# A change to a kernel

A Trainium2 kernel in raw Bass. Each change is traced through the code before it is run; then its result is given, and at the end why.

## The inputs

From the reference program:

~~~python
kernel_name = 'mk_adaln_d2_jaxref_r8_e6a54d'
~~~

The reference program's inputs, by name, type and shape:

~~~text
L0_attn_x: float32 [8, 512, 128]
L0_attn_W_qkv: float32 [128, 384]
L0_attn_b_qkv: float32 [384]
L0_attn_W_out: float32 [128, 128]
L0_attn_b_out: float32 [128]
L0_ffn_gate_w: float32 [8, 128]
L0_ffn_rms_w: float32 [128]
L0_ffn_W1: float32 [8, 352, 128]
L0_ffn_W2: float32 [8, 352, 128]
L0_ffn_W3: float32 [8, 128, 352]
L0_c: float32 [8, 128]
L0_wmod: float32 [128, 768]
L1_attn_Wq: float32 [128, 128]
L1_attn_bq: float32 [128]
L1_attn_Wk: float32 [128, 128]
L1_attn_bk: float32 [128]
L1_attn_Wv: float32 [128, 1024]
L1_attn_bv: float32 [1024]
L1_attn_gamma: float32 [128]
L1_attn_beta: float32 [128]
L1_ffn_w_gate: float32 [352, 128]
L1_ffn_w_up: float32 [352, 128]
L1_ffn_w_down: float32 [128, 352]
L1_c: float32 [8, 128]
L1_wmod: float32 [128, 768]
~~~

## The kernel

This version passes the check below. Parts that the changes do not touch are left out, as marked.

~~~python
import math
from contextlib import ExitStack
import concourse.bass as bass
from concourse import mybir
F32 = mybir.dt.float32
BF16 = mybir.dt.bfloat16
U32 = mybir.dt.uint32
ALU = mybir.AluOpType
ACT = mybir.ActivationFunctionType
AX = mybir.AxisListType
P = 128
B, S, D = 8, 512, 128
TB = S // P
E, DE = 8, 352
# ... lines 15 to 17 left out
BANK = 512
class Attention:
    def __init__(self, heads, causal):
        self.heads, self.causal = heads, causal
        self.dk = D // heads
        pairs = [(i, j) for i in range(3) for j in range(3)]
        self.pairs = pairs if 9 * self.dk <= 96 else [p for p in pairs if sum(p) <= 2]
        self.prows = len(self.pairs) * self.dk
        self.arows = 6 if causal else 0
        self.krows = self.prows + self.arows
        self.rows = self.krows + 3
        self.groups = heads // 4
        if causal:
            self.stiles = [[(h, 3, 0)] for h in range(4)]
            self.stiles += [[(h, 2, 0), (h, 0, 384)] for h in range(4)]
            self.stiles += [[(h, 1, 0), (h + 1, 1, 256)] for h in (0, 2)]
            self.units = [[(h, 0, 0), (h, 1, 512), (h, 3, 896)] for h in range(4)]
            self.units += [[(h, 2, 256 * h) for h in range(4)]]
        else:
            self.stiles = [[(h, q, 0)] for h in range(4) for q in range(TB)]
            self.units = [[(h, 2 * k, 0), (h, 2 * k + 1, 512)] for k in range(2) for h in range(4)]
        self.place = {(h, k): (u, c) for u, unit in enumerate(self.units) for h, k, c in unit}
    def keys(self, q):
        return P * (q + 1) if self.causal else S
# ... lines 42 to 121 stand in the diff
    def carry(self, tick):
        self.engine.tensor_copy(tick[:, 0:1], tick[:, 1:2])
    def then(self, instruction):
        self.n += 1
        instruction.then_inc(self.semaphore, 1)
        self.engine.wait_ge(self.semaphore, self.base + self.n)
def spread(row, blocks=TB):
    return row.unsqueeze(1).broadcast_to([P, blocks, row.shape[-1]])
def moments(nc, steps, stats, mv, source, tick):
    for t in range(TB):
        last = nc.vector.bn_stats(stats[:, t, :], source(t))
    steps.then(last)
    steps.carry(tick)
    for t in range(TB):
        last = nc.vector.bn_aggr(mv[:, t, :], stats[:, t, :])
    steps.then(last)
def modulation_phase(nc, res, layer, half):
    mods, silu_c, wmod, banks = res["mods"], res["silu_c"], res["wmod"], res["banks"]
    with ExitStack() as ctx:
# ... lines 141 to 144 left out
        def _(pe):
# ... lines 146 to 151 left out
        def _(dve):
# ... lines 153 to 156 left out
            steps.then(nc.vector.tensor_scalar(res["sign"][:, :, :], banks[:, :, 2 * D:3 * D], -1.0, None,
                                               ALU.mult))
            steps.then(nc.vector.scalar_tensor_tensor(mods[:, :, 2, :], banks[:, :, 2 * D:3 * D], 0.25,
                                                      res["sign"][:, :, :], ALU.max, ALU.max))
            steps.then(nc.vector.tensor_scalar(res["sign"][:, :, :], banks[:, :, 2 * D:3 * D], 0.0, 2.0,
                                               ALU.is_ge, ALU.mult))
# ... lines 163 to 172 stand in the diff
    scratch, ident, identb = res["scratch"], res["ident"], res["identb"]
    st = banks[:, 0:4, :].rearrange("p (n a) c -> p n (a c)", a=2)
    sc = banks[:, 4:6, :]
    pv = banks[:, 6, :]
    misc = banks[:, 7, :]
    with ExitStack() as ctx:
        def sb(n, shape, dt=F32):
            return ctx.enter_context(nc.sbuf_tensor(f"{name}_{n}", shape, dt))
        def sem(n):
            return ctx.enter_context(nc.semaphore(f"{name}_{n}"))
        stats = sb("stats", [P, TB, 6])
        mv = sb("mv", [P, TB, 2])
        rstd = sb("rstd", [P, TB])
        hn = sb("hn", [P, TB, D])
        hT = sb("hT", [P, S])
        proj = sb("proj", [P, 2, S])
        rest = sb("rest", [P, 2, S])
        parts = sb("parts", [P, 2, 3, S], BF16)
        negmax = sb("negmax", [P, 4, TB])
        mrest = sb("mrest", [16, P])
        mparts = sb("mparts", [16, 3, P], BF16)
        ot = sb("ot", [P, S])
        rec = sb("rec", [P, 16])
        attn = sb("attn", [P, TB, D])
        aT = sb("aT", [P, S])
        chain = sem("chain")
# ... lines 199 to 205 stand in the diff
        st_ready, p_ready = sem("st_ready"), sem("p_ready")
        pv_ready, ot_ready = sem("pv_ready"), sem("ot_ready")
        rec_ready, out_chain = sem("rec_ready"), sem("out_chain")
        block = ctx.enter_context(nc.Block())
        def nth(kind, task):
            n, at, k = task
# ... lines 212 to 248 stand in the diff
                        sp.dma_start(dst.rearrange("p h (q t) -> p (h q) t", q=TB), mparts[:, i, :])\
                            .then_inc(mrows_ready, 16)
# ... lines 251 to 279 stand in the diff
        def _(act):
            def do(n, at, k):
                if n == "HT":
                    act.wait_ge(misc_ready, nth("misc", (n, at, k)))
                    if att.causal:
                        nc.scalar.activation(hT[:, :], misc, ACT.Copy).then_inc(misc_read, 1)
                    else:
                        nc.scalar.activation(hT[:, :], misc, ACT.Identity, bias=w["beta"][:, 0:1],
                                             scale=w["gamma"][:, 0:1]).then_inc(misc_read, 1)
# ... lines 289 to 297 stand in the diff
                    wait(act, pv_ready, at.value(lambda b: TB * (G * b + g - 1)))
                    nc.scalar.activation(pt[:, g % 2, u, :], st[:, (NU * g + u) % 2, :], ACT.Exp)\
# ... lines 300 to 306 stand in the diff
                    nc.scalar.activation(aT[:, :], misc, ACT.Copy).then_inc(misc_read, 1)
# ... lines 308 to 335 stand in the diff
                    for t in range(TB):
                        last = nc.vector.tensor_tensor(
                            vaug[:, at.odd, t, 0:H, 0:dk],
                            misc[:, t * D:(t + 1) * D].rearrange("p (h d) -> p h d", d=dk),
                            w["bv"][:, :].rearrange("p (h d) -> p h d", d=dk), ALU.add)
                    last.then_inc(misc_read, 1)
                if n == "S":
# ... lines 343 to 349 stand in the diff
                        last = nc.vector.tensor_reduce(negmax[:, h:h + 2, q],
                                                       bank.rearrange("p (h k) -> p h k", h=2),
                                                       AX.X, ALU.max, negate=True)
                    else:
                        for h, q, c in cuts:
                            last = nc.vector.tensor_reduce(negmax[:, h, q:q + 1],
                                                           bank[:, c:c + att.keys(q)],
                                                           AX.X, ALU.max, negate=True)
                    last.then_inc(s_read, 1)
                if n == "M":
                    dve.wait_ge(misc_ready, nth("misc", (n, at, k)))
                    wait(dve, mrows_ready, at.value(lambda b: 48 * (G * b + k)))
                    done = at.value(lambda b: 2 * (G * b + k))
                    nc.vector.tensor_copy(mparts[:, 0, :], misc[0:16, 0:P]).then_inc(mchain, 1)
                    dve.wait_ge(mchain, done + 1)
                    nc.vector.tensor_tensor(mrest[:, :], misc[0:16, 0:P], mparts[:, 0, :],
                                            ALU.subtract).then_inc(misc_read, 1)
                    dve.wait_ge(misc_read, nth("misc", (n, at, k)))
                    nc.vector.tensor_copy(mparts[:, 1, :], mrest[:, :]).then_inc(mchain, 1)
                    dve.wait_ge(mchain, done + 2)
                    nc.vector.tensor_tensor(mparts[:, 2, :], mrest[:, :], mparts[:, 1, :],
                                            ALU.subtract).then_inc(mparts_ready, 1)
                if n == "OT":
                    dve.wait_ge(misc_ready, nth("misc", (n, at, k)))
# ... lines 374 to 381 left out
                    nc.vector.reciprocal(r, o[:, :, :, dk]).then_inc(rec_ready, 1)
                    dve.wait_ge(rec_ready, at.value(lambda b: G * b + k + 1))
                    nc.vector.tensor_tensor(dst.rearrange("p q (h d) -> p q h d", d=dk),
                                            o[:, :, :, 0:dk],
                                            r.unsqueeze(3).broadcast_to(list(r.shape) + [dk]),
                                            ALU.mult).then_inc(misc_read, 1)
                if n == "P2":
                    steps = Steps(dve, out_chain, at.value(lambda b: (3 if att.causal else 2) * b))
                    if att.causal:
                        dve.wait_ge(misc_ready, nth("misc", (n, at, k)))
                        nc.vector.tensor_tensor(attn[:, :, :], misc.rearrange("p (t d) -> p t d", t=TB),
                                                spread(w["bo"][:, :]), ALU.add).then_inc(misc_read, 1)
                    dve.wait_ge(misc_read, nth("misc", ("P2" if att.causal else "OT", at,
# ... lines 395 to 403 left out
        def _(pe):
            def turn(n, at, k):
                wait(pe, misc_read, at.value(lambda b: order.nth["misc", (n, b, k)] - 1))
            def do(n, at, k):
                odd = at.odd
                if n == "HT":
                    pe.wait_ge(hn_ready, at.value(lambda b: LN * (b + 1)))
# ... lines 411 to 413 left out
                    last.then_inc(misc_ready, 1)
                if n in ("Q", "K"):
                    turn(n, at, k)
                    s = int(n == "K")
                    nc.tensor.matmul(misc, w["wqk"][:, s * D:(s + 1) * D], hT[:, :],
                                     start=True, stop=True).then_inc(misc_ready, 1)
                if n == "V":
                    turn(n, at, k)
                    for t in range(TB):
                        last = nc.tensor.matmul(misc[:, t * D:(t + 1) * D], hT[:, t * P:(t + 1) * P],
                                                w["wv"], start=True, stop=True)
                    last.then_inc(misc_ready, 1)
# ... lines 426 to 432 stand in the diff
                        end = c + att.keys(q)
                        last = nc.tensor.matmul(bank[:, c:end],
                                                qs[0:att.krows, odd, 4 * g + h, q * P:(q + 1) * P],
                                                ks[0:att.krows, odd, 4 * g + h, 0:att.keys(q)],
                                                start=True, stop=not att.causal)
                        if att.causal:
                            last = nc.tensor.matmul(bank[:, end - P:end], identb[:, :], res["mask"][:, 0, :],
                                                    start=False, stop=True)
                    last.then_inc(s_ready, 1)
                if n == "M":
                    pe.wait_ge(s_read, at.value(lambda b: NS * (G * b + k + 1)))
                    turn(n, at, k)
                    nc.tensor.transpose(misc[0:16, 0:P], negmax[:, :, :].rearrange("p h q -> p (h q)"),
                                        ident[:, :]).then_inc(misc_ready, 1)
                if n == "U":
                    g, u = divmod(k, NU)
                    if u == 0:
                        pe.wait_ge(mrows_ready, at.value(lambda b: 48 * (G * b + g + 1)))
                    wait(pe, p_ready, at.value(lambda b: order.nth["U", (n, b, k)] - 2))
                    for h, kb, c in att.units[u]:
                        first = att.first_query(kb)
                        dst = st[:, (NU * g + u) % 2, c:c + S - first]
# ... lines 455 to 460 left out
                    last.then_inc(st_ready, 1)
                if n == "PV":
                    g, kb = divmod(k, TB)
                    if kb == 0:
                        pe.wait_ge(p_ready, at.value(lambda b: NU * (G * b + g + 1)))
                        wait(pe, ot_ready, group(at, g))
                    first = att.first_query(kb)
# ... lines 468 to 474 left out
                if n == "OT":
                    pe.wait_ge(ot_ready, at.value(lambda b: G * b + k + 1))
# ... lines 477 to 481 left out
                    else:
                        heads = ident[:, :].rearrange("p (t a c) -> p a t c", t=2, a=2)
# ... lines 484 to 489 left out
                    last.then_inc(misc_ready, 1)
                if n == "P1" and att.causal:
# ... lines 492 to 494 left out
                    last.then_inc(misc_ready, 1)
                if n == "P2" and att.causal:
# ... lines 497 to 500 left out
                    last.then_inc(misc_ready, 1)
            run(pe, do)
def moe_phase(nc, res):
    X, mods, banks, w, ident = res["X"], res["mods"], res["banks"], res["moe"], res["ident"]
    up, gt, down, misc = banks[:, 0:2, :], banks[:, 2:4, :], banks[:, 4:6, :], banks[:, 6, :]
    with ExitStack() as ctx:
        def sb(n, shape, dt=F32):
            return ctx.enter_context(nc.sbuf_tensor(f"moe_{n}", shape, dt))
        def sem(n):
            return ctx.enter_context(nc.semaphore(f"moe_{n}"))
        stats = sb("stats", [P, TB, 6])
        mv = sb("mv", [P, TB, 2])
        rstd = sb("rstd", [P, TB])
        hn = sb("hn", [P, TB, D])
# ... lines 515 to 524 left out
        share = sb("share", [P, 2, TB, E])
# ... lines 526 to 528 left out
        chain, out_chain = sem("chain"), sem("out_chain")
        var_ready, rstd_ready, yn_ready = sem("var_ready"), sem("rstd_ready"), sem("yn_ready")
        misc_ready, misc_read = sem("misc_ready"), sem("misc_read")
        gap_ready, half_ready, share_ready = sem("gap_ready"), sem("half_ready"), sem("share_ready")
        ug_ready, silu_ready, hid_ready = sem("ug_ready"), sem("silu_ready"), sem("hid_ready")
        down_ready, down_read = sem("down_ready"), sem("down_read")
        block = ctx.enter_context(nc.Block())
        LINKS = 16
        def run(engine, pre, expert, finish):
            pre(At(0), 0)
            pre(At(0), 1)
            def body(at):
                first, last = at.number == 0, at.number == B - 1
                for e in range(E):
                    expert(at, e)
                    if e:
                        finish(at, e - 1)
                    elif not first:
                        finish(at + -1, E - 1)
                    if e in (1, 4) and not last:
                        pre(at + 1, e // 4)
            rotate(engine, body)
            finish(At(B - 1), E - 1)
        @block.gpsimd
        def _(pool):
            def pre(at, part):
                if part == 0:
                    for r in range(2):
                        pool.wait_ge(var_ready, at.value(lambda b: 2 * b + r + 1))
                        nc.gpsimd.tensor_tensor(rstd[:, :], mv[:, :, 1], res["power"][:, 0:TB], ALU.pow)\
                            .then_inc(rstd_ready, 1)
            run(pool, pre, lambda at, e: None, lambda at, e: None)
        @block.scalar
        def _(act):
            def pre(at, part):
                if part == 0:
                    act.wait_ge(misc_ready, at.value(lambda b: 2 * b + 1))
                    wait(act, ug_ready, at.value(lambda b: 3 * E * (b - 1)))
                    nc.scalar.activation(yT[:, at.odd, :], misc, ACT.Copy).then_inc(misc_read, 1)
                else:
                    act.wait_ge(gap_ready, at.value(lambda b: b + 1))
                    nc.scalar.activation(half[:, :], gap[:, :], ACT.Tanh, scale=0.5).then_inc(half_ready, 1)
            def expert(at, e):
                for c in range(3):
                    n = 3 * e + c
                    act.wait_ge(ug_ready, at.value(lambda b: 3 * E * b + n + 1))
                    wait(act, hid_ready, at.value(lambda b: 3 * E * b + n - 1))
# ... lines 576 to 579 left out
        def _(dve):
            def pre(at, part):
# ... lines 582 to 667 left out
        def _(pe):
            def pre(at, part):
# ... lines 670 to 704 left out
class Quantizer:
    STEPS = 9
    def __init__(self, nc, sb, width, tick):
        self.nc, self.tick = nc, tick
        self.unit = sb("unit", [P, width // FP4])
        self.inverse = sb("inverse", [P, width // FP4])
        self.z = sb("z", [P, width])
        self.split = sb("split", [P, width])
        self.grid = sb("grid", [P, width])
        self.large = sb("large", [P, width], U32)
    def __call__(self, steps, out, x):
        v, width = self.nc.vector, x.shape[-1]
        n = width // FP4
        unit, inverse = self.unit[:, 0:n], self.inverse[:, 0:n]
# ... lines 719 to 723 left out
        steps.then(v.tensor_reduce(unit, blocks(x), AX.X, ALU.max, apply_absolute_value=True))
# ... lines 725 to 735 left out
def fp4_phase(nc, res, out_dram):
    X, mods, banks, w, ident = res["X"], res["mods"], res["banks"], res["fp4"], res["ident"]
    gt, up, misc = banks[:, 0:2, 0:DE], banks[:, 2:4, 0:DE], banks[:, 4, :]
    turned, down = banks[:, 5:7, :], banks[:, 7, :]
    Q = 9
    with ExitStack() as ctx:
        def sb(n, shape, dt=F32):
            return ctx.enter_context(nc.sbuf_tensor(f"fp4_{n}", shape, dt))
        def sem(n):
            return ctx.enter_context(nc.semaphore(f"fp4_{n}"))
# ... lines 746 to 748 left out
        stats = sb("stats", [P, TB, 6])
        mv = sb("mv", [P, TB, 2])
        rstd = sb("rstd", [P, TB])
        hn = sb("hn", [P, TB, D])
# ... lines 753 to 758 left out
        chain, hid_chain, out_chain = sem("chain"), sem("hid_chain"), sem("out_chain")
        var_ready, rstd_ready, xq_ready = sem("var_ready"), sem("rstd_ready"), sem("xq_ready")
        misc_ready, xT_ready = sem("misc_ready"), sem("xT_ready")
# ... lines 762 to 765 left out
        def run(engine, pre, first, second):
            pre(At(0))
            def body(at):
                first(at)
                if at.number != B - 1:
                    pre(at + 1)
                second(at)
            rotate(engine, body)
        nothing = lambda at: None
        @block.sync
        def _(sp):
# ... lines 777 to 782 left out
            sp.wait_ge(stored, 16 * B)
        @block.gpsimd
        def _(pool):
            def pre(at):
                pool.wait_ge(var_ready, at.value(lambda b: b + 1))
                nc.gpsimd.tensor_tensor(rstd[:, :], mv[:, :, 1], res["power"][:, 0:TB], ALU.pow)\
                    .then_inc(rstd_ready, 1)
            run(pool, pre, nothing, nothing)
        @block.scalar
        def _(act):
            def pre(at):
                act.wait_ge(misc_ready, at.value(lambda b: b + 1))
                wait(act, gu_ready, at.value(lambda b: TB * (b - 1)))
                nc.scalar.activation(xT[:, at.odd, :], misc, ACT.Copy).then_inc(xT_ready, 1)
            def first(at):
                for t in range(TB):
                    act.wait_ge(gu_ready, at.value(lambda b: TB * b + t + 1))
                    wait(act, hid_ready, at.value(lambda b: TB * b + t - 1))
                    nc.scalar.activation(silu[:, t % 2, :], gt[:, t % 2, :], ACT.Silu).then_inc(silu_ready, 1)
            def second(at):
                for t in range(TB):
                    act.wait_ge(turned_ready, at.value(lambda b: TB * b + t + 1))
                    wait(act, down_ready, at.value(lambda b: TB * b + t - 1))
# ... lines 806 to 811 left out
        def _(dve):
# ... lines 813 to 823 left out
            def pre(at):
                steps = Steps(dve, chain, at.value(lambda b: (5 + Q) * b))
                moments(nc, steps, stats, mv, lambda t: X[:, at.index, t, :], res["tick"])
                nc.vector.tensor_scalar(mv[:, :, 1], mv[:, :, 1], 1e-5, None, ALU.add).then_inc(var_ready, 1)
                wait(dve, misc_ready, at.value(lambda b: b))
                dve.wait_ge(rstd_ready, at.value(lambda b: b + 1))
# ... lines 830 to 841 left out
            def first(at):
                for t in range(TB):
                    dve.wait_ge(silu_ready, at.value(lambda b: TB * b + t + 1))
                    if t == 0:
                        wait(dve, turned_ready, at.value(lambda b: TB * b))
# ... lines 847 to 862 left out
        def _(pe):
# ... lines 864 to 875 left out
            def pre(at):
                pe.wait_ge(xq_ready, at.value(lambda b: b + 1))
                wait(pe, xT_ready, at.value(lambda b: b))
                for t in range(TB):
                    last = nc.tensor.transpose(misc[:, t * P:(t + 1) * P], hn[:, t, :], ident[:, :])
                last.then_inc(misc_ready, 1)
            def first(at):
                pe.wait_ge(xT_ready, at.value(lambda b: b + 1))
                for t in range(TB):
                    wait(pe, hid_ready, at.value(lambda b: TB * b + t - 1))
# ... lines 886 to 889 left out
            def second(at):
                pe.wait_ge(hq_ready, at.value(lambda b: b + 1))
                wait(pe, out_chain, at.value(lambda b: 2 * b))
                for t in range(TB):
                    wait(pe, hidT_ready, at.value(lambda b: TB * b + t - 1))
# ... lines 895 to 901 left out
            def product(at, t):
                pe.wait_ge(hidT_ready, at.value(lambda b: TB * b + t + 1))
                for c in range(3):
                    last = nc.tensor.matmul(down[:, t * D:(t + 1) * D], hidT[0:CH[c], t % 2, c, :],
                                            wdT[0:CH[c], c, :], start=c == 0, stop=c == 2)
                last.then_inc(down_ready, 1)
# ... lines 908 to 913 stand in the diff
        res = {
            "X": sb("X", [P, B, TB, D]), "mods": sb("mods", [P, B, 3, D]), "sign": sb("sign", [P, B, D]),
# ... lines 916 to 922 stand in the diff
        banks = res["banks"]
        res["banks"] = banks[:, :, :]
        loaded = ctx.enter_context(nc.semaphore("loaded"))
        folded = ctx.enter_context(nc.semaphore("folded"))
        c_loaded = ctx.enter_context(nc.semaphore("c_loaded"))
        c_silu = ctx.enter_context(nc.semaphore("c_silu"))
# ... lines 929 to 947 left out
        with ExitStack() as actx:
            def asb(n, shape, dt=F32):
                return actx.enter_context(nc.sbuf_tensor(n, shape, dt))
            def stacks(ctx_, tag):
                for n, shape, dt in (("qs", [P, 2, 16, S], BF16), ("ks", [P, 2, 16, S], BF16),
                                     ("vaug", [P, 2, TB, 16, SPARE], F32), ("pt", [P, 2, 8, 2 * BANK], F32)):
                    if (n, tag) == ("pt", "a"):
                        shape = [P, 2, len(L0.units), 2 * BANK]
                    if (n, tag) in (("qs", "c"), ("ks", "c"), ("vaug", "c")):
                        shape = shape[:-2] + [8] + shape[-1:]
                    res[n] = ctx_.enter_context(nc.sbuf_tensor(f"{n}_{tag}", shape, dt))
            stacks(actx, "a")
            def load(sp):
                for dst, src in ((cT[:, 0, :], i["c0T"]), (cT[:, 1, :], i["c1T"])):
                    sp.dma_start(dst, src).then_inc(c_loaded, 16)
# ... lines 963 to 977 left out
                for p in range(2):
                    L.append((res["qs"][L0.prows:L0.krows, p, :, :], i["slopes"]))
                    L.append((res["ks"][L0.prows:L0.rows, p, :, :], i["places"]))
                for dst, src in L:
                    sp.dma_start(dst, src).then_inc(loaded, 16)
                sp.wait_ge(loaded, 16 * (len(L) + B))
            NL = 16 * (20 + 4 + B)
# ... lines 985 to 991 stand in the diff
                for n in range(2):
                    nc.vector.tensor_copy(res["silu_c"][:, n, :, :],
                                          cT[:, n, :].unsqueeze(2).broadcast_to([P, B, P]))
                dve.wait_ge(loaded, NL)
                nc.vector.tensor_reduce(c["wvf"][:, :], res["pt"][:, 0, 0, :].rearrange("p (n c) -> p n c", c=8),
                                        AX.X, ALU.add)
# ... lines 998 to 1007 left out
        with ExitStack() as mctx:
# ... lines 1009 to 1014 left out
            def load(sp):
# ... lines 1016 to 1018 left out
                for dst, src in L:
                    sp.dma_start(dst, src).then_inc(m_loaded, 16)
                sp.wait_ge(m_loaded, 16 * len(L))
# ... lines 1022 to 1024 left out
        with ExitStack() as cctx:
            stacks(cctx, "c")
            ones_loaded = ctx.enter_context(nc.semaphore("ones_loaded"))
            def load(sp):
# ... lines 1029 to 1031 left out
                sp.wait_ge(ones_loaded, 32)
# ... lines 1033 to 1038 left out
        with ExitStack() as dctx:
# ... lines 1040 to 1044 left out
            def load(sp):
                sp.wait_ge(zeroed, 2)
# ... lines 1047 to 1049 left out
                for dst, src in L:
                    sp.dma_start(dst, src).then_inc(d_loaded, 16)
                sp.wait_ge(d_loaded, 16 * len(L))
# ... lines 1053 to 1056 left out
            modulation_phase(nc, res, 1, 1)
            fp4_phase(nc, res, out)
def kernel(**inputs):
    import ml_dtypes
    import numpy as np
    import concourse.bacc as bacc
    from concourse.bass_utils import run_bass_kernel_spmd
# ... lines 1064 to 1077 stand in the diff
    arrays["ident"] = np.eye(P, dtype=np.float32)
    arrays["identb"] = np.eye(P, dtype=bf16)
    arrays["iota"] = lay(np.broadcast_to(np.arange(E, dtype=np.float32), (P, E)))
    later = np.triu(np.full((P, P), -1e30, np.float32), 1)
    arrays["mask"] = lay(np.stack([later, later.T], 1).astype(bf16))
    slope = np.float32(2.0 ** -0.5) ** np.arange(1, 17, dtype=np.float32)
    slope = np.array([2.0 ** (-0.5 * (n + 1)) for n in range(16)], np.float32)
    parts, left = [], slope
    for _ in range(3):
# ... lines 1087 to 1100 left out
~~~

## The check

Each version is built for the chip and then run in the instruction-level simulator with its race detector on. The run must end, and the outputs must be finite and agree with the reference within bounds. A version can fail by a data race, a semaphore race, a deadlock, NaN or inf, wrong values, a read of memory that it has not written, or a refusal by the build. The simulator fills memory that was never written with NaN and refuses most reads of bytes that still belong to an earlier tile.

## Change 1, to the kernel above

~~~diff
--- before.py
+++ after.py
@@ -42,80 +42,67 @@
     def first_query(self, k):
         return P * k if self.causal else 0
 class Order:
-    def __init__(self, att):
-        self.att = att
-        self.tasks = {b: self.batch(b) for b in range(B)}
-        self.start = [("HT", 0, 0), ("Q", 0, 0), ("K", 0, 0), ("V", 0, 0)]
-        self.start += [("S", 0, k) for k in range(len(att.stiles))] + [("M", 0, 0)]
-        last = (B - 1) * att.groups + att.groups - 1
-        self.end = self.pv(last) + [("P1", B - 1, 0), ("P2", B - 1, 0)]
-        self.count, self.nth = {}, {}
-        kinds = {"S": ["S"], "U": ["U"], "PV": ["PV"], "OE": ["OE"], "HT": ["misc", "pre"],
-                 "Q": ["misc", "pre"], "K": ["misc", "pre"], "V": ["misc", "pre"],
-                 "M": ["misc", "M"], "OT": ["misc", "OT"], "P1": ["misc"], "P2": ["misc"]}
-        if not att.causal:
-            kinds["P1"] = kinds["P2"] = []
-        for t in self.start + [t for b in range(B) for t in self.tasks[b]] + self.end:
-            for kind in kinds[t[0]]:
-                self.count[kind] = self.count.get(kind, 0) + 1
-                self.nth[kind, t] = self.count[kind]
-    def pv(self, group):
-        b, g = divmod(group, self.att.groups)
-        return [("PV", b, 4 * g + k) for k in range(TB)] + [("OE", b, g), ("OT", b, g)]
-    def batch(self, b):
-        att, n, out = self.att, len(self.att.stiles), []
-        for g in range(att.groups):
-            group = b * att.groups + g
-            more = group + 1 < B * att.groups
-            nb, ng = divmod(group + 1, att.groups)
-            scores = [("S", nb, ng * n + k) for k in range(n)] if more else []
-            units = [("U", b, g * len(att.units) + u) for u in range(len(att.units))]
-            past = self.pv(group - 1) if group else []
-            pre = [(x, b + 1, 0) for x in ("HT", "Q", "K", "V")] if g == 0 and b + 1 < B else []
-            post = [("P1", b - 1, 0), ("P2", b - 1, 0)] if g == 0 and b else []
-            out += scores[:4]
-            scores = scores[4:]
-            share = -(-len(scores) // (len(units) - 1))
-            for u, unit in enumerate(units):
-                out += [unit] + scores[:share]
-                scores = scores[share:]
-                out += past[:1]
-                past = past[1:]
-                if u >= 1:
-                    out += pre[:1]
-                    pre = pre[1:]
-            out += past + pre + post
-            if more:
-                out += [("M", nb, ng)]
-        return out
+    def __init__(self, att, when, edge, offset):
+        G, NS, NU = att.groups, len(att.stiles), len(att.units)
+        timed = []
+        for g in range(B * G):
+            b, k = divmod(g, G)
+            timed += [(g - 1 + n / NS, ("S", b, k * NS + n)) for n in range(NS)]
+            timed += [(g + when["M"], ("M", b, k))]
+            timed += [(g + when["U"] + n / NU, ("U", b, k * NU + n)) for n in range(NU)]
+            done = g + when["U"] + 1
+            timed += [(done + when["PV"] + 0.18 * n, ("PV", b, TB * k + n)) for n in range(TB)]
+            timed += [(done + when["OE"], ("OE", b, k)), (done + when["OT"], ("OT", b, k))]
+        for b in range(B):
+            timed += [(b * G + G - 1 + when["U"] + 1 + when[n], (n, b, 0)) for n in ("P1", "P2")]
+            timed += [((b - 1) * G + when[n], (n, b, 0)) for n in PREPARE if n in when]
+        timed.sort(key=lambda x: x[0])
+        self.first, self.last = edge, B - 1 - edge
+        self.slices = {b: [] for b in range(B)}
+        for t, task in timed:
+            self.slices[min(max(int((t + offset) // G), 0), B - 1)].append(task)
+        like = self.slices[self.first]
+        for b in range(self.first, self.last + 1):
+            assert self.slices[b] == [(n, c + b - self.first, k) for n, c, k in like], b
+        shared = ["HT", "Q", "K", "V", "M", "OT"] + (["P1", "P2"] if att.causal else [])
+        self.nth, count = {}, {}
+        for _, task in timed:
+            kind = "misc" if task[0] in shared else task[0]
+            count[kind] = count.get(kind, 0) + 1
+            self.nth[kind, task] = count[kind]
+PREPARE = ("L0", "L1", "L2", "HT", "Q", "K", "CQ", "CK", "V")
 class At:
-    def __init__(self, number=None, it=None, parity=None):
-        self.number, self.it, self.parity = number, it, parity
+    def __init__(self, number=None, it=None, first=None, turns=0):
+        self.number, self.it, self.first, self.turns = number, it, first, turns
     def __add__(self, n):
         if self.it is None:
             return At(self.number + n)
-        return At(it=self.it, parity=self.parity + n)
+        return At(it=self.it, first=self.first + n, turns=self.turns)
     @property
     def index(self):
-        return self.number if self.it is None else self.it * 2 + (1 + self.parity)
+        return self.number if self.it is None else self.it * 2 + self.first
     @property
     def odd(self):
-        return self.number % 2 if self.it is None else (1 + self.parity) % 2
+        return (self.number if self.it is None else self.first) % 2
     def value(self, of):
         if self.it is None:
             return of(self.number)
-        low, high, third = (of(1 + self.parity + 2 * n) for n in range(3))
-        assert third - high == high - low
-        return self.it * (high - low) + low
+        of_turn = [of(self.first + 2 * n) for n in range(self.turns)]
+        more = of_turn[1] - of_turn[0]
+        assert of_turn == [of_turn[0] + n * more for n in range(self.turns)]
+        return self.it * more + of_turn[0]
 def wait(engine, semaphore, value):
     if not isinstance(value, int) or value > 0:
         engine.wait_ge(semaphore, value)
-def rotate(engine, body):
-    body(At(0))
-    with engine.Fori(0, (B - 2) // 2) as it:
-        for parity in range(2):
-            body(At(it=it, parity=parity))
-    body(At(B - 1))
+def rotate(engine, body, first=1, last=B - 2):
+    for b in range(first):
+        body(At(b))
+    turns = (last - first + 1) // 2
+    with engine.Fori(0, turns) as it:
+        for n in range(2):
+            body(At(it=it, first=first + n, turns=turns))
+    for b in range(last + 1, B):
+        body(At(b))
 class Steps:
     def __init__(self, engine, semaphore, base):
         self.engine, self.semaphore, self.base, self.n = engine, semaphore, base, 0
@@ -163,10 +150,10 @@
             nc.vector.scalar_tensor_tensor(mods[:, :, 2, :], res["sign"][:, :, :], -1.0,
                                            mods[:, :, 2, :], ALU.add, ALU.mult)
 def attention_phase(nc, res, att, name):
-    order = Order(att)
+    order = Order(att, att.when, att.edge, att.offset)
     H, dk, G = att.heads, att.dk, att.groups
     NS, NU, LN = len(att.stiles), len(att.units), 1 if att.causal else 2
-    NP = len(att.pairs)
+    NL = len(att.pairs) + 3
     scale = 1.0 / math.sqrt(dk)
     X, mods, banks = res["X"], res["mods"], res["banks"]
     qs, ks, vaug, pt, w = res["qs"], res["ks"], res["vaug"], res["pt"], res[name]
@@ -199,7 +186,7 @@
         var_ready, rstd_ready, hn_ready = sem("var_ready"), sem("rstd_ready"), sem("hn_ready")
         misc_ready = sem("misc_ready")
         misc_read = sem("misc_read")
-        split_chain, parts_ready = sem("split_chain"), sem("parts_ready")
+        rest_ready, second_ready, parts_ready = sem("rest_ready"), sem("second_ready"), sem("parts_ready")
         scratch_ready, stacks_ready = sem("scratch_ready"), sem("stacks_ready")
         s_ready, s_read = sem("s_ready"), sem("s_read")
         mchain, mparts_ready, mrows_ready = sem("mchain"), sem("mparts_ready"), sem("mrows_ready")
@@ -212,37 +199,39 @@
             return at.value(lambda b: order.nth[kind, (n, b, k)])
         def group(at, g):
             return at.value(lambda b: G * b + g)
-        def before(task, b, g):
-            b, g = divmod(G * b + g - 1, G)
-            return 0 if b < 0 else order.nth["misc", (task, b, g)]
-        def follow(do):
+        def run(engine, do):
             def body(at):
-                like = 1 if at.it is not None else at.number
-                for n, b, k in order.tasks[like]:
+                like = order.first + (at.first - order.first) % 2 if at.it is not None else at.number
+                for n, b, k in order.slices[like]:
                     do(n, at + (b - like), k)
-            return body
-        def run(engine, do):
-            for n, b, k in order.start:
-                do(n, At(b), k)
-            rotate(engine, follow(do))
-            for n, b, k in order.end:
-                do(n, At(b), k)
+            rotate(engine, body, order.first, order.last)
         @block.sync
         def _(sp):
             def do(n, at, k):
-                if n == "V":
-                    sp.wait_ge(parts_ready, at.value(lambda b: b + 1))
-                    for s in range(2):
-                        sp.dma_start(scratch[s].rearrange("i p t -> p i t"), parts[:, s, :, :])\
-                            .then_inc(scratch_ready, 16)
-                    sp.wait_ge(scratch_ready, at.value(lambda b: 32 * (b + 1)))
-                    for m, (i, j) in enumerate(att.pairs):
-                        for s, part, stack in ((0, i, qs), (1, j, ks)):
-                            sp.dma_start(stack[m * dk:(m + 1) * dk, at.odd, 0:H, :],
-                                         scratch[s, part].rearrange("(h d) t -> d h t", d=dk))\
+                if n == "CQ":
+                    sp.wait_ge(parts_ready, at.value(lambda b: 2 * b + 1))
+                    sp.dma_start(scratch[0].rearrange("i p t -> p i t"), parts[:, 0, :, :])\
+                        .then_inc(scratch_ready, 16)
+                if n == "CK":
+                    sp.wait_ge(parts_ready, at.value(lambda b: 2 * b + 2))
+                    sp.dma_start(scratch[1, 0], parts[:, 1, 0, :]).then_inc(scratch_ready, 16)
+                    wait(sp, st_ready, at.value(lambda b: NU * G * (b - 1)))
+                    sp.dma_start(scratch[1, 1:3].rearrange("i p t -> p i t"), parts[:, 1, 1:3, :])\
+                        .then_inc(scratch_ready, 16)
+                    sp.wait_ge(scratch_ready, at.value(lambda b: 48 * (b + 1)))
+                    m = 0
+                    for i in range(3):
+                        n = sum(p[0] == i for p in att.pairs)
+                        sp.dma_start(ks[m * dk:(m + n) * dk, at.odd, 0:H, :],
+                                     scratch[1, 0:n].rearrange("j (d h) t -> (j d) h t", d=dk))\
+                            .then_inc(stacks_ready, 16)
+                        for m in range(m, m + n):
+                            sp.dma_start(qs[m * dk:(m + 1) * dk, at.odd, 0:H, :],
+                                         scratch[0, i].rearrange("(d h) t -> d h t", d=dk))\
                                 .then_inc(stacks_ready, 16)
+                        m += 1
                 if n == "M":
-                    sp.wait_ge(mparts_ready, nth("M", (n, at, k)))
+                    sp.wait_ge(mparts_ready, group(at, k + 1))
                     for i in range(3):
                         row = att.krows + i
                         dst = qs[row:row + 1, at.odd, 4 * k:4 * k + 4, :]
@@ -251,29 +240,20 @@
             run(sp, do)
         @block.gpsimd
         def _(pool):
-            def pool_tick():
-                t = res["pool_tick"]
-                nc.gpsimd.tensor_tensor(t[:, 0:1], t[:, 1:2], t[:, 1:2], ALU.mult)
             def do(n, at, k):
-                if n == "HT":
-                    for r in range(LN):
-                        pool.wait_ge(var_ready, at.value(lambda b: LN * b + r + 1))
-                        nc.gpsimd.tensor_tensor(rstd[:, :], mv[:, :, 1], res["power"][:, 0:TB], ALU.pow)\
-                            .then_inc(rstd_ready, 1)
-                if n == "K":
+                if n in ("L0", "L1")[:LN]:
+                    pool.wait_ge(var_ready, at.value(lambda b: LN * b + int(n[1]) + 1))
+                    nc.gpsimd.tensor_tensor(rstd[:, :], mv[:, :, 1], res["power"][:, 0:TB], ALU.pow)\
+                        .then_inc(rstd_ready, 1)
+                if n in ("Q", "K"):
+                    s = int(n == "K")
                     pool.wait_ge(misc_read, nth("misc", (n, at, k)))
-                    wait(pool, scratch_ready, at.value(lambda b: 32 * b))
-                    done = at.value(lambda b: 3 * b)
-                    pool_tick()
-                    nc.gpsimd.tensor_copy(parts[:, :, 0, :], proj[:, :, :]).then_inc(split_chain, 1)
-                    pool.wait_ge(split_chain, done + 1)
-                    nc.gpsimd.tensor_tensor(rest[:, :, :], proj[:, :, :], parts[:, :, 0, :],
-                                            ALU.subtract).then_inc(split_chain, 1)
-                    pool.wait_ge(split_chain, done + 2)
-                    pool_tick()
-                    nc.gpsimd.tensor_copy(parts[:, :, 1, :], rest[:, :, :]).then_inc(split_chain, 1)
-                    pool.wait_ge(split_chain, done + 3)
-                    nc.gpsimd.tensor_tensor(parts[:, :, 2, :], rest[:, :, :], parts[:, :, 1, :],
+                    nc.gpsimd.tensor_tensor(rest[:, s, :], proj[:, s, :], parts[:, s, 0, :],
+                                            ALU.subtract).then_inc(rest_ready, 1)
+                if n in ("CQ", "CK"):
+                    s = int(n == "CK")
+                    pool.wait_ge(second_ready, at.value(lambda b: 2 * b + s + 1))
+                    nc.gpsimd.tensor_tensor(parts[:, s, 2, :], rest[:, s, :], parts[:, s, 1, :],
                                             ALU.subtract).then_inc(parts_ready, 1)
             run(pool, do)
         @block.scalar
@@ -289,9 +269,16 @@
                 if n in ("Q", "K"):
                     s = int(n == "K")
                     act.wait_ge(misc_ready, nth("misc", (n, at, k)))
-                    wait(act, parts_ready, at.value(lambda b: b))
+                    wait(act, rest_ready, at.value(lambda b: 2 * b))
                     nc.scalar.activation(proj[:, s, :], misc, ACT.Identity, bias=w["bqk"][:, s:s + 1],
+                                         scale=1.0 if s else scale)
+                    wait(act, scratch_ready, at.value(lambda b: 48 * b))
+                    nc.scalar.activation(parts[:, s, 0, :], misc, ACT.Identity, bias=w["bqk"][:, s:s + 1],
                                          scale=1.0 if s else scale).then_inc(misc_read, 1)
+                if n in ("CQ", "CK"):
+                    s = int(n == "CK")
+                    act.wait_ge(rest_ready, at.value(lambda b: 2 * b + s + 1))
+                    nc.scalar.activation(parts[:, s, 1, :], rest[:, s, :], ACT.Copy).then_inc(second_ready, 1)
                 if n == "U":
                     g, u = divmod(k, NU)
                     act.wait_ge(st_ready, nth("U", (n, at, k)))
@@ -300,7 +287,7 @@
                         .then_inc(p_ready, 1)
                 if n == "OE":
                     act.wait_ge(pv_ready, at.value(lambda b: TB * (G * b + k + 1)))
-                    wait(act, misc_ready, at.value(lambda b: before("OT", b, k)))
+                    wait(act, rec_ready, group(at, k))
                     nc.scalar.activation(ot[:, :], pv, ACT.Copy).then_inc(ot_ready, 1)
                 if n == "P1" and att.causal:
                     act.wait_ge(misc_ready, nth("misc", (n, at, k)))
@@ -308,28 +295,35 @@
             run(act, do)
         @block.vector
         def _(dve):
-            def layer_norm(steps, at, r):
-                def source(t):
-                    return X[:, at.index, t, :] if r == 0 else hn[:, t, :]
-                moments(nc, steps, stats, mv, source, res["tick"])
+            LINKS = 2 * LN + 2
+            def measure(at, r):
+                steps = Steps(dve, chain, at.value(lambda b: LINKS * b + 4 * r))
+                moments(nc, steps, stats, mv, lambda t: X[:, at.index, t, :] if r == 0 else hn[:, t, :],
+                        res["tick"])
                 nc.vector.tensor_scalar(mv[:, :, 1], mv[:, :, 1], 1e-5, None, ALU.add)\
                     .then_inc(var_ready, 1)
+            def normalize(at, r):
                 dve.wait_ge(rstd_ready, at.value(lambda b: LN * b + r + 1))
                 for t in range(TB):
-                    last = nc.vector.tensor_scalar(hn[:, t, :], source(t), mv[:, t, 0:1],
-                                                   rstd[:, t:t + 1], ALU.subtract, ALU.mult)
+                    last = nc.vector.tensor_scalar(hn[:, t, :], X[:, at.index, t, :] if r == 0 else hn[:, t, :],
+                                                   mv[:, t, 0:1], rstd[:, t:t + 1], ALU.subtract, ALU.mult)
                 return last
             def do(n, at, k):
-                if n == "HT":
-                    steps = Steps(dve, chain, at.value(lambda b: (2 * LN + 2) * b))
-                    steps.then(layer_norm(steps, at, 0))
+                if n == "L0":
+                    measure(at, 0)
+                if n == "L1":
+                    wait(dve, rest_ready, at.value(lambda b: 2 * b))
+                    steps = Steps(dve, chain, at.value(lambda b: LINKS * b + 2))
+                    steps.then(normalize(at, 0))
                     steps.then(nc.vector.tensor_tensor(hn[:, :, :], hn[:, :, :],
                                                        spread(mods[:, at.index, 1, :]), ALU.mult))
                     nc.vector.tensor_tensor(hn[:, :, :], hn[:, :, :], spread(mods[:, at.index, 0, :]),
                                             ALU.add).then_inc(hn_ready, 1)
                     if LN == 2:
                         dve.wait_ge(hn_ready, at.value(lambda b: 2 * b + 1))
-                        layer_norm(steps, at, 1).then_inc(hn_ready, 1)
+                        measure(at, 1)
+                if n == "L2":
+                    normalize(at, 1).then_inc(hn_ready, 1)
                 if n == "V":
                     dve.wait_ge(misc_ready, nth("misc", (n, at, k)))
                     wait(dve, pv_ready, at.value(lambda b: TB * G * (b - 1)))
@@ -343,7 +337,7 @@
                     g, tile = divmod(k, NS)
                     dve.wait_ge(s_ready, nth("S", (n, at, k)))
                     if tile == 0:
-                        wait(dve, misc_ready, at.value(lambda b: before("M", b, g)))
+                        wait(dve, mchain, at.value(lambda b: 2 * (G * b + g)))
                     bank, cuts = sc[:, (NS * g + tile) % 2, :], att.stiles[tile]
                     if len(cuts) == 2 and cuts[0][1] == cuts[1][1]:
                         h, q, _ = cuts[0]
@@ -426,7 +420,7 @@
                 if n == "S":
                     g, tile = divmod(k, NS)
                     if k == 0:
-                        pe.wait_ge(stacks_ready, at.value(lambda b: 32 * NP * (b + 1)))
+                        pe.wait_ge(stacks_ready, at.value(lambda b: 16 * NL * (b + 1)))
                     wait(pe, s_read, at.value(lambda b: order.nth["S", (n, b, k)] - 2))
                     bank = sc[:, (NS * g + tile) % 2, :]
                     for h, q, c in att.stiles[tile]:
@@ -908,6 +902,12 @@
             run(pe, pre, first, second)
 def adaln_two_layers(nc, i, out):
     L0, L1 = Attention(16, True), Attention(8, False)
+    L0.edge, L0.offset = 1, 0.0
+    L0.when = {"M": 0.08, "U": 0.5, "PV": 0.1, "OE": 0.75, "OT": 0.9, "P1": 1.15, "P2": 1.3,
+               "L0": 0.0, "L1": 0.2, "HT": 0.4, "Q": 0.6, "CQ": 0.95, "K": 0.8, "CK": 1.15, "V": 1.8}
+    L1.edge, L1.offset = 1, 0.0
+    L1.when = {"M": 0.08, "U": 0.5, "PV": 0.1, "OE": 0.75, "OT": 0.9, "P1": 1.15, "P2": 1.15,
+               "L0": 0.0, "L1": 0.1, "L2": 0.2, "HT": 0.3, "Q": 0.35, "CQ": 0.5, "K": 0.42, "CK": 0.55, "V": 1.7}
     with ExitStack() as ctx:
         def sb(n, shape, dt=F32):
             return ctx.enter_context(nc.sbuf_tensor(n, shape, dt))
@@ -916,7 +916,7 @@
             "silu_c": sb("silu_c", [P, 2, B, P]), "wmod": sb("wmod", [P, 2, 6 * D]),
             "ident": sb("ident", [P, P]), "identb": sb("identb", [P, P], BF16),
             "mask": sb("mask", [P, 2, P], BF16), "iota": sb("iota", [P, E]), "power": sb("power", [P, 8]),
-            "tick": sb("tick", [P, 2]), "pool_tick": sb("pool_tick", [P, 2]),
+            "tick": sb("tick", [P, 2]),
             "banks": ctx.enter_context(nc.psum_tensor("banks", [P, 8, BANK], F32)),
             "scratch": nc.dram_tensor("scratch", (2, 3, P, S), BF16, kind="Internal").ap(),
         }
@@ -985,7 +985,6 @@
             def vector(dve):
                 nc.vector.memset(res["power"][:, :], -0.5)
                 nc.vector.memset(res["tick"][:, :], 0.0)
-                nc.vector.memset(res["pool_tick"][:, :], 0.0)
                 nc.vector.memset(res["vaug"][:, :, :, :, L0.dk + 1:SPARE], 0.0)
                 nc.vector.memset(res["vaug"][:, :, :, :, L0.dk], 1.0)
                 dve.wait_ge(c_silu, 1)
@@ -1064,14 +1063,19 @@
     a = {k: np.asarray(v) for k, v in inputs.items()}
     bf16 = ml_dtypes.bfloat16
     lay = np.ascontiguousarray
+    def turn(m, heads):
+        return lay(m.reshape(m.shape[:-1] + (heads, -1)).swapaxes(-1, -2).reshape(m.shape))
+    def qkv(m):
+        return lay(np.concatenate([turn(m[..., 0:D], 16), turn(m[..., D:2 * D], 16), m[..., 2 * D:]], -1))
     arrays = {
-        "x": a["L0_attn_x"], "W_qkv": a["L0_attn_W_qkv"], "b_qkv": a["L0_attn_b_qkv"],
+        "x": a["L0_attn_x"], "W_qkv": qkv(a["L0_attn_W_qkv"]), "b_qkv": qkv(a["L0_attn_b_qkv"]),
         "W_out": a["L0_attn_W_out"], "b_out": a["L0_attn_b_out"],
         "routerT": lay(a["L0_ffn_gate_w"].T), "rms_w": a["L0_ffn_rms_w"],
         "W1T": lay(a["L0_ffn_W1"].reshape(E * DE, D).T), "W2T": lay(a["L0_ffn_W2"].reshape(E * DE, D).T),
         "W3T": lay(a["L0_ffn_W3"].transpose(2, 0, 1)),
         "c0T": lay(a["L0_c"].T), "wmod0": a["L0_wmod"], "c1T": lay(a["L1_c"].T), "wmod1": a["L1_wmod"],
-        "Wq": a["L1_attn_Wq"], "bq": a["L1_attn_bq"], "Wk": a["L1_attn_Wk"], "bk": a["L1_attn_bk"],
+        "Wq": turn(a["L1_attn_Wq"], 8), "bq": turn(a["L1_attn_bq"], 8),
+        "Wk": turn(a["L1_attn_Wk"], 8), "bk": turn(a["L1_attn_bk"], 8),
         "Wv": a["L1_attn_Wv"], "bv": a["L1_attn_bv"], "gamma": a["L1_attn_gamma"], "beta": a["L1_attn_beta"],
         "w_gate": a["L1_ffn_w_gate"], "w_up": a["L1_ffn_w_up"], "w_down": a["L1_ffn_w_down"],
     }
~~~

### Trace

1. The hunks, in order.
- `Order`, `At`, `wait`, `rotate`: tasks are now sorted by a time and cut into `slices`. `At` carries `first` and `turns`.
- `attention_phase` head: `Order(att, att.when, att.edge, att.offset)`, and `NL = len(att.pairs) + 3`.
- Semaphores: `split_chain` goes; `rest_ready` and `second_ready` come.
- `run`; sync: `CQ`, `CK` with `scratch`, `qs`, `ks`, and waits on `parts_ready`, `st_ready`, `scratch_ready`. `M` waits on `group(at, k + 1)`.
- gpsimd: `L0`/`L1`, `Q`/`K` and `CQ`/`CK`; `pool_tick` goes.
- scalar: `Q`/`K` write `proj` and `parts[.., 0]`; `CQ`/`CK` write `parts[.., 1]`; `OE` waits on `rec_ready`.
- vector: `measure` and `normalize` replace `layer_norm`; `S` tile 0 waits on `mchain`.
- tensor: the `stacks_ready` count becomes `16 * NL * (b + 1)`.
- Tail: the `when` tables, `pool_tick` removed, and the Q/K weights and biases permuted by `turn`.

2. `At` and `rotate`. With `first=1`, `last=6`, `turns` is 3. The first body covers b = 1, 3, 5 and the second 2, 4, 6, and `value` tests all three. With `at + 1` the largest batch is 2+1+4 = 7, which exists. `index` is `it * 2 + first`. The `like` slice for `first` 1 is 1 and for 2 is 2. The moe and fp4 phases use the defaults and get the same batches as before. This closes.

3. The slices. Floor division of a sorted time is monotone, and clipping keeps it so, so every engine walks the tasks in `timed` order. Batch 0 preparation in layer 0 falls at HT -3.6, Q -3.4, K -3.2, CQ -3.05, CK -2.85, V -2.2, ahead of S at -1.0. Several times tie to within rounding (S at .7 and U at .5+.2, for example). A rounding difference between batches could trip the assert. The .7 case worked out for groups 1, 2, 3, 4 and 8 gives the same float both ways. The rest is not computed, and stays a small risk.

4. Layer norm chain. With LN=1, `LINKS` is 4: L0 uses links 1 and 2, L1 uses 3 and 4. With LN=2, `LINKS` is 6: L0 uses 1, 2; L1 uses 3, 4; `measure(at, 1)` has base +4 and uses 5, 6. `var_ready` rises once per `measure`, which matches `LN * b + int(n[1]) + 1`. Does `hn` get overwritten before HT of the previous batch reads it? `wait(dve, rest_ready, 2 * b)` needs both Q and K of b-1, each behind `misc_read`, which follows HT. Closed by that wait.

5. Split chain. ACT writes `proj` after `rest_ready` 2b and `parts[.., 0]` after `scratch_ready` 48b, and the increment sits on the second activation. The Trainium skill states that ScalarE's queue is strict FIFO, so the earlier activation is ahead of the incrementing one. Pool then writes `rest`, ACT writes part 1 after `rest_ready` 2b+s+1, and Pool writes part 2 after `second_ready` 2b+s+1. The Q, K, CQ, CK order keeps these counts right.

6. DMA counts. CQ issues 1 and CK issues 2 writes to scratch: 48 per batch, matching `48 * (b + 1)`, which is waited on in full before the reads. Stacks: dk=8 gives 9 pairs plus 3 `ks` loads = 12; dk=16 gives 6 with n = 3, 2, 1, plus 3 = 9. Both equal NL. After the inner loop `m` is the last row block and `m += 1` moves on. The reused name `n` becomes an integer, and the later `n == "M"` is false, as wanted.

7. Is `scratch[0]` overwritten by CQ(b) while stack loads of b-1 read it? PE takes S(b-1, 0) at G(b-1)-1 with the full `stacks_ready`, before Q(b) at G(b-1)+0.6 or +0.35. CQ(b) depends on Q(b). Closed. The stacks of parity b were last read by U of b-2, and `wait(sp, st_ready, NU * G * (b - 1))` covers all of those.

8. Layout. `turn` puts column d*heads+h, and the DMA reads `(d h)`. In `j (d h) t -> (j d) h t`, the j step P*S equals dk*H*S, so (j d) merges. The destination takes its partitions from dim 0 alone, as needed. This closes.

9. `OE`: `rec_ready >= G*b+k` means every earlier OT passed DVE's `misc_ready` wait, so PE has read `ot`. OT(g-1) is at g+1.4 and OE(g) at g+2.25, so the order allows it.

10. `S` on the vector engine: `if tile == 0: wait(dve, mchain, at.value(lambda b: 2 * (G * b + g)))`. Who raises `mchain`? Only the DVE's own `M` branch does, in the printed lines: `tensor_copy(mparts[:, 0, :], ...)` and `tensor_copy(mparts[:, 1, :], ...)`, each by 1. Its base `done = 2 * (G * b + k)` confirms exactly two per M. Does M of group g-1 come earlier in the DVE stream than S tile 0 of group g?

11. Times in layer 0: G=4, NS=10. S of global group g, tile n, is at `g - 1 + n / NS`. Group 1, tile 0, is at 0.0. M of group 0 is at `g + when["M"]` = 0.08. The sorted order is S(0, k=9) at -0.1, S(0, k=10) at 0.0, M(0,0) at 0.08, S(0, k=11) at 0.1. Both 0.0 and 0.08 fall in slice 0, so `rotate` runs them in that order.

12. At S(0, k=10), `divmod(10, 10)` gives g=1, tile=0, and the wait value is 2*(0+1) = 2. `mchain` is then 0, because group 0 tile 0 asked for value 0 (skipped by `wait`) and no M has run. The two increments stand in M(0,0), behind this wait on the same in-order stream. The DVE stops for ever.

13. Can another engine free it? PE can do S(0, k=10) and M(0,0), whose waits are `s_read >= 10` and its turn on `misc`. The transpose of `negmax` thus completes and raises `misc_ready`, but the DVE no longer waits for that here. SP waits for `mparts_ready`, ACT for `st_ready`, and PE for `mrows_ready` at U. All of these hang on the DVE. The old wait on `misc_ready` was raised by PE and had no such loop; the new one points back at a later instruction of its own engine.

14. The same shape recurs. A middle trip, group 13 tile 0, is at 12.0 and waits for 26, while M(12) is at 12.08. The last, group 31, is at 30.0 and waits for 62, while M(30) is at 30.08. Layer 1 with NS=16 has tile 0 at g-1 and M(g-1) at g-0.92, also after it.

15. Weighing. The self-wait on `mchain` at the second head group of batch 0 is certain on every schedule. Before it, no race, bad operand or wrong count was found. The only earlier risk is the build-time assert on tied times, which is possible but unproven. The forecast is a deadlock, with the vector engine waiting for `mchain >= 2`.

Verdict before the run: it deadlocks (chance of passing: 4 in 100).

### Result

The version deadlocked.

~~~text
DeadlockException: Deadlock detected!
simulate(): machine quiescent with 41 timeline(s) still parked — deadlock:
  core 0 I-177: parked on SemWait { wait: SyncWait { sync_type: semaphore, id: 122, ant_name: Some("a_mparts_ready"), wait_mode: sem_ge_imm, wait_value: Some(1), wait_reg: None }, receive_overhead_ns: 0 }
  core 0 I-2161: parked on SemWait { wait: SyncWait { sync_type: semaphore, id: 120, ant_name: Some("a_s_read"), wait_mode: sem_ge_imm, wait_value: Some(11), wait_reg: None }, receive_overhead_ns: 29 }
  core 0 I-356: parked on SemWait { wait: SyncWait { sync_type: semaphore, id: 109, ant_name: Some("a_var_ready"), wait_mode: sem_ge_imm, wait_value: Some(2), wait_reg: None }, receive_overhead_ns: 35 }
[cut]
~~~

## Trying a fix

Steps 10 to 13 found it. In the cut message, `a_mparts_ready` 1 is SP's wait in M(0,0); `a_s_read` 11 is PE's before S(0, k=12). PE's transpose has therefore been issued, and that event is what must release `negmax`.

~~~diff
--- before.py
+++ after.py
@@ -338,5 +338,6 @@
                     dve.wait_ge(s_ready, nth("S", (n, at, k)))
                     if tile == 0:
-                        wait(dve, mchain, at.value(lambda b: 2 * (G * b + g)))
+                        wait(dve, misc_ready, at.value(
+                            lambda b: order.nth.get(("misc", ("M", *divmod(G * b + g - 1, G))), 0)))
                     bank, cuts = sc[:, (NS * g + tile) % 2, :], att.stiles[tile]
                     if len(cuts) == 2 and cuts[0][1] == cuts[1][1]:
~~~

PE raises this `misc_ready` count after transposing the previous group's `negmax`. Its M needs only `s_read` and `misc_read` counts from tasks ahead of S tile 0, since no other misc task falls between +0.0 and +0.08; layer 1's tile 1 also passes. Only group 0 finds no key and skips. The middle batches have equal slices, so `value` stays linear. Left-out PE lines and faults behind the deadlock remain the risk; a pass is likely. Chance of passing: 83 in 100.

The patched version passed the check.

The pass shows that with the wait on PE's `misc_ready` neither layer deadlocks; the patched version was not run on a chip. The printed part of the message does not show the DVE's own wait, but the version that passes differs only in that wait. The patch cures the fault. It keeps the new task order and gives up only the changed wait line. The reductions still wait for the transpose that frees the one `negmax`. Another place is `when["M"]`: at -0.05, M would precede the next group's tile 0 in both layers (not run).

## Why change 1 failed

An engine must not wait for an increment that only its own later instructions give. The rule comes from the code's one stream per engine, and the Trainium skill's tensor engine page calls DVE strict FIFO, so a chip would hang too (not run). Before the change, `start` and `batch` put each M ahead of the next group's scores, and the wait was on `misc_ready`, which another engine raises.

The trace in hindsight. Steps 10 to 12 decided it, with the right cause. Step 13 is false in two places. "PE for `mrows_ready` at U": PE stops earlier, at S k=12 (time 0.2, before U at 0.5), on `s_read`. "ACT for `st_ready`": HT of batch 1 is timed 0.4, before U at 0.5, so ACT meets its `misc_ready` wait first. Step 3 left the slice assert open; the program was built and simulated, so it did not fire. The patched version leaves the split chain, DMA counts and `OE` wait of steps 4 to 9 unchanged, and it passes.

To carry over. When a reordering lets one task start before an earlier group's task, check for each wait whether its increments stand later in the same engine's stream, or come from another engine that itself waits for instructions standing later in that stream. Check also which event orders the new write of a buffer that the two tasks share after the earlier task's read.
